# Block size and ring depth of the edge-row gather pipeline

A Trainium2 kernel in raw Bass, reviewed for correctness before it was run.

## The reference

~~~python
import numpy as np
import jax
import jax.numpy as jnp
def _softmax(x, axis=-1):
    return jax.nn.softmax(x, axis=axis)
def _gelu(x):
    return jax.nn.gelu(x, approximate=True)
def _silu(x):
    return jax.nn.silu(x)
def _sigmoid(x):
    return jax.nn.sigmoid(x)
def _layernorm(x, axis=-1, eps=1e-05):
    m = jnp.mean(x, axis=axis, keepdims=True)
    v = jnp.var(x, axis=axis, keepdims=True)
    return (x - m) / jnp.sqrt(v + eps)
def _scatter_add(tgt, idx, src, axis=0):
    return tgt.at[idx].add(src)
def _segment_sum(src, seg, n):
    return jax.ops.segment_sum(src, seg, n)
kernel_name = 'mk_gnn_resnorm_d4_gnn_r16_52db4a'
def setup_inputs(seed: int=0):
    np.random.seed(seed)
    _w = jnp.asarray
    def _rec_inputs():
        import jax
        import jax.numpy as jnp
        _gk = jax.random.key(seed)
        x = -0.000202 + 1 * jax.random.normal(jax.random.fold_in(_gk, 1), (6250, 64), jnp.float32)
        src = jax.random.randint(jax.random.fold_in(_gk, 2), (200000,), 0, 6250, jnp.int32)
        dst = jax.random.randint(jax.random.fold_in(_gk, 3), (200000,), 0, 6250, jnp.int32)
        _o = jnp.argsort(dst, stable=True)
        src = src[_o]
        dst = dst[_o]
        edge_attr_32 = 0.000189758 + 1.00013 * jax.random.normal(jax.random.fold_in(_gk, 12), (200000, 32), jnp.float32)
        edge_weight = jax.random.uniform(jax.random.fold_in(_gk, 14), (200000,), jnp.float32, 0.0, 0.999999)
        return (x, src, dst, edge_attr_32, edge_weight)
    x, src, dst, edge_attr_32, edge_weight = _rec_inputs()
    def _L0_gnn_setup():
        import jax, jax.numpy as jnp
        import numpy as np
        N, E, H, F = (6250, 62500, 4, 64)
        D_IN = 64
        def _gat_conv(x, src, dst, W, al, ar, b, act):
            z = (x @ W).reshape(N, H, F)
            el = jnp.sum(z * al, axis=-1)
            er = jnp.sum(z * ar, axis=-1)
            e = jax.nn.leaky_relu(el[src] + er[dst], 0.2)
            m = jax.ops.segment_max(e, dst, num_segments=N)
            ex = jnp.exp(e - m[dst])
            s = jax.ops.segment_sum(ex, dst, num_segments=N)
            alpha = ex / s[dst]
            msg = z[src] * alpha[..., None]
            out = jax.ops.segment_sum(msg, dst, num_segments=N) + b
            return act(out)
        key = jax.random.key(seed)
        ks = jax.random.split(key, 12)
        sc_in = 1.0 / np.sqrt(D_IN)
        sc_f = 1.0 / np.sqrt(F)
        return {'x': jax.random.normal(ks[0], (N, D_IN), jnp.float32), 'src': jax.random.randint(ks[1], (E,), 0, N, jnp.int32), 'dst': jax.random.randint(ks[2], (E,), 0, N, jnp.int32), 'W1': jax.random.normal(ks[3], (D_IN, H * F), jnp.float32) * sc_in, 'al1': jax.random.normal(ks[4], (H, F), jnp.float32) * sc_f, 'ar1': jax.random.normal(ks[5], (H, F), jnp.float32) * sc_f, 'b1': jnp.zeros((H, F), jnp.float32), 'W2': jax.random.normal(ks[6], (F, H * F), jnp.float32) * sc_f, 'al2': jax.random.normal(ks[7], (H, F), jnp.float32) * sc_f, 'ar2': jax.random.normal(ks[8], (H, F), jnp.float32) * sc_f, 'b2': jnp.zeros((H, F), jnp.float32)}
    _L0_gnn_all = _L0_gnn_setup()
    _L0_gnn_in = {k: v for k, v in _L0_gnn_all.items() if k in ('W1', 'al1', 'ar1', 'b1', 'W2', 'al2', 'ar2', 'b2')}
    del _L0_gnn_all
    def _L1_gnn_setup():
        import jax, jax.numpy as jnp
        import numpy as np
        N = 6250
        E = 100000
        D_IN = 64
        D_OUT = 64
        N_LAYERS = 3
        def gcn_conv(x, W, b, src, dst, ew):
            n = x.shape[0]
            loop = jnp.arange(n)
            src2 = jnp.concatenate([src, loop])
            dst2 = jnp.concatenate([dst, loop])
            ew2 = jnp.concatenate([ew, jnp.ones((n,), dtype=x.dtype)])
            deg = jax.ops.segment_sum(ew2, dst2, num_segments=n)
            dinv = jnp.where(deg > 0, jax.lax.rsqrt(deg), 0.0)
            norm = dinv[src2] * ew2 * dinv[dst2]
            h = x @ W
            msg = h[src2] * norm[:, None]
            out = jax.ops.segment_sum(msg, dst2, num_segments=n)
            return out + b
        key = jax.random.key(seed)
        ks = jax.random.split(key, 12)
        x = jax.random.normal(ks[0], (N, D_IN), dtype=jnp.float32)
        edge_index = jax.random.randint(ks[1], (2, E), 0, N, dtype=jnp.int64)
        edge_attr = jax.random.uniform(ks[2], (E,), dtype=jnp.float32)
        W0 = jax.random.normal(ks[3], (D_IN, D_OUT), dtype=jnp.float32) / np.sqrt(D_IN)
        b0 = jnp.zeros((D_OUT,), dtype=jnp.float32)
        W1 = jax.random.normal(ks[4], (D_OUT, D_OUT), dtype=jnp.float32) / np.sqrt(D_OUT)
        b1 = jnp.zeros((D_OUT,), dtype=jnp.float32)
        W2 = jax.random.normal(ks[5], (D_OUT, D_OUT), dtype=jnp.float32) / np.sqrt(D_OUT)
        b2 = jnp.zeros((D_OUT,), dtype=jnp.float32)
        d_cat = D_IN + N_LAYERS * D_OUT
        Wf = jax.random.normal(ks[6], (d_cat, D_OUT), dtype=jnp.float32) / np.sqrt(d_cat)
        bf = jnp.zeros((D_OUT,), dtype=jnp.float32)
        return {'x': x, 'edge_index': edge_index, 'edge_attr': edge_attr, 'W0': W0, 'b0': b0, 'W1': W1, 'b1': b1, 'W2': W2, 'b2': b2, 'Wf': Wf, 'bf': bf}
    _L1_gnn_all = _L1_gnn_setup()
    _L1_gnn_in = {k: v for k, v in _L1_gnn_all.items() if k in ('W0', 'b0', 'W1', 'b1', 'W2', 'b2', 'Wf', 'bf')}
    del _L1_gnn_all
    def _L2_gnn_setup():
        import jax, jax.numpy as jnp
        import numpy as np
        N_NODES = 3125
        N_EDGES = 50000
        D_FEAT = 64
        key = jax.random.key(seed)
        k1, k2 = jax.random.split(key)
        x = jax.random.normal(k1, (N_NODES, D_FEAT), dtype=jnp.float32)
        edge_index = jax.random.randint(k2, (2, N_EDGES), 0, N_NODES, dtype=jnp.int64)
        return {'x': x, 'edge_index': edge_index}
    _L2_gnn_all = _L2_gnn_setup()
    _L2_gnn_in = {k: v for k, v in _L2_gnn_all.items() if k in ()}
    del _L2_gnn_all
    def _L3_gnn_setup():
        import jax, jax.numpy as jnp
        import numpy as np
        EPS = 1e-05
        def _egnn_conv(x, src, dst, edge_attr_emb_src, W, b, bias, n_nodes):
            h = x @ W + b
            msg = h[src] + edge_attr_emb_src
            agg = jax.ops.segment_sum(msg, dst, num_segments=n_nodes) + h
            return jax.nn.relu(agg) + bias
        def _batchnorm(x, gamma, beta):
            mu = jnp.mean(x, axis=0)
            var = jnp.var(x, axis=0)
            return (x - mu) * jax.lax.rsqrt(var + EPS) * gamma + beta
        key = jax.random.key(seed)
        ks = jax.random.split(key, 20)
        N, E, F, ED, H = (6250, 100000, 64, 32, 64)
        inp = {'x': jax.random.normal(ks[0], (N, F), dtype=jnp.float32), 'edge_index': jax.random.randint(ks[1], (2, E), 0, N, dtype=jnp.int64), 'edge_attr': jax.random.normal(ks[2], (E, ED), dtype=jnp.float32), 'W1': jax.random.normal(ks[3], (F, H), dtype=jnp.float32) * (1.0 / np.sqrt(F)), 'b1': jax.random.normal(ks[4], (H,), dtype=jnp.float32) * 0.01, 'We1': jax.random.normal(ks[5], (ED, H), dtype=jnp.float32) * (1.0 / np.sqrt(ED)), 'be1': jax.random.normal(ks[6], (H,), dtype=jnp.float32) * 0.01, 'bias1': jnp.zeros((H,), dtype=jnp.float32), 'W2': jax.random.normal(ks[7], (H, H), dtype=jnp.float32) * (1.0 / np.sqrt(H)), 'b2': jax.random.normal(ks[8], (H,), dtype=jnp.float32) * 0.01, 'We2': jax.random.normal(ks[9], (ED, H), dtype=jnp.float32) * (1.0 / np.sqrt(ED)), 'be2': jax.random.normal(ks[10], (H,), dtype=jnp.float32) * 0.01, 'bias2': jnp.zeros((H,), dtype=jnp.float32), 'g1': jnp.ones((H,), dtype=jnp.float32), 'beta1': jnp.zeros((H,), dtype=jnp.float32), 'g2': jnp.ones((H,), dtype=jnp.float32), 'beta2': jnp.zeros((H,), dtype=jnp.float32)}
        return inp
    _L3_gnn_all = _L3_gnn_setup()
    _L3_gnn_in = {k: v for k, v in _L3_gnn_all.items() if k in ('W1', 'b1', 'We1', 'be1', 'bias1', 'W2', 'b2', 'We2', 'be2', 'bias2', 'g1', 'beta1', 'g2', 'beta2')}
    del _L3_gnn_all
    return {'x': x, 'src': src, 'dst': dst, 'edge_attr_32': edge_attr_32, 'edge_weight': edge_weight, 'L0_gnn_W1': _L0_gnn_in['W1'], 'L0_gnn_al1': _L0_gnn_in['al1'], 'L0_gnn_ar1': _L0_gnn_in['ar1'], 'L0_gnn_b1': _L0_gnn_in['b1'], 'L0_gnn_W2': _L0_gnn_in['W2'], 'L0_gnn_al2': _L0_gnn_in['al2'], 'L0_gnn_ar2': _L0_gnn_in['ar2'], 'L0_gnn_b2': _L0_gnn_in['b2'], 'L1_gnn_W0': _L1_gnn_in['W0'], 'L1_gnn_b0': _L1_gnn_in['b0'], 'L1_gnn_W1': _L1_gnn_in['W1'], 'L1_gnn_b1': _L1_gnn_in['b1'], 'L1_gnn_W2': _L1_gnn_in['W2'], 'L1_gnn_b2': _L1_gnn_in['b2'], 'L1_gnn_Wf': _L1_gnn_in['Wf'], 'L1_gnn_bf': _L1_gnn_in['bf'], 'L3_gnn_W1': _L3_gnn_in['W1'], 'L3_gnn_b1': _L3_gnn_in['b1'], 'L3_gnn_We1': _L3_gnn_in['We1'], 'L3_gnn_be1': _L3_gnn_in['be1'], 'L3_gnn_bias1': _L3_gnn_in['bias1'], 'L3_gnn_W2': _L3_gnn_in['W2'], 'L3_gnn_b2': _L3_gnn_in['b2'], 'L3_gnn_We2': _L3_gnn_in['We2'], 'L3_gnn_be2': _L3_gnn_in['be2'], 'L3_gnn_bias2': _L3_gnn_in['bias2'], 'L3_gnn_g1': _L3_gnn_in['g1'], 'L3_gnn_beta1': _L3_gnn_in['beta1'], 'L3_gnn_g2': _L3_gnn_in['g2'], 'L3_gnn_beta2': _L3_gnn_in['beta2']}
def reference(x, src, dst, edge_attr_32, edge_weight, L0_gnn_W1, L0_gnn_al1, L0_gnn_ar1, L0_gnn_b1, L0_gnn_W2, L0_gnn_al2, L0_gnn_ar2, L0_gnn_b2, L1_gnn_W0, L1_gnn_b0, L1_gnn_W1, L1_gnn_b1, L1_gnn_W2, L1_gnn_b2, L1_gnn_Wf, L1_gnn_bf, L3_gnn_W1, L3_gnn_b1, L3_gnn_We1, L3_gnn_be1, L3_gnn_bias1, L3_gnn_W2, L3_gnn_b2, L3_gnn_We2, L3_gnn_be2, L3_gnn_bias2, L3_gnn_g1, L3_gnn_beta1, L3_gnn_g2, L3_gnn_beta2):
    import jax
    import jax.numpy as jnp
    def _L0_gnn_ref(x, src, dst, W1, al1, ar1, b1, W2, al2, ar2, b2):
        import jax, jax.numpy as jnp
        import numpy as np
        N, E, H, F = (6250, 62500, 4, 64)
        D_IN = 64
        def _gat_conv(x, src, dst, W, al, ar, b, act):
            z = (x @ W).reshape(N, H, F)
            el = jnp.sum(z * al, axis=-1)
            er = jnp.sum(z * ar, axis=-1)
            e = jax.nn.leaky_relu(el[src] + er[dst], 0.2)
            m = jax.ops.segment_max(e, dst, num_segments=N)
            ex = jnp.exp(e - m[dst])
            s = jax.ops.segment_sum(ex, dst, num_segments=N)
            alpha = ex / s[dst]
            msg = z[src] * alpha[..., None]
            out = jax.ops.segment_sum(msg, dst, num_segments=N) + b
            return act(out)
        h = _gat_conv(x, src, dst, W1, al1, ar1, b1, jnp.tanh)
        h = h.mean(axis=-2)
        h = _gat_conv(h, src, dst, W2, al2, ar2, b2, lambda v: v)
        return h.mean(axis=-2)
    def _L1_gnn_ref(x, edge_index, edge_attr, W0, b0, W1, b1, W2, b2, Wf, bf):
        import jax, jax.numpy as jnp
        import numpy as np
        N = 6250
        E = 100000
        D_IN = 64
        D_OUT = 64
        N_LAYERS = 3
        def gcn_conv(x, W, b, src, dst, ew):
            n = x.shape[0]
            loop = jnp.arange(n)
            src2 = jnp.concatenate([src, loop])
            dst2 = jnp.concatenate([dst, loop])
            ew2 = jnp.concatenate([ew, jnp.ones((n,), dtype=x.dtype)])
            deg = jax.ops.segment_sum(ew2, dst2, num_segments=n)
            dinv = jnp.where(deg > 0, jax.lax.rsqrt(deg), 0.0)
            norm = dinv[src2] * ew2 * dinv[dst2]
            h = x @ W
            msg = h[src2] * norm[:, None]
            out = jax.ops.segment_sum(msg, dst2, num_segments=n)
            return out + b
        src, dst = (edge_index[0], edge_index[1])
        xs = [x]
        for W, b in ((W0, b0), (W1, b1), (W2, b2)):
            xs.append(jax.nn.relu(gcn_conv(xs[-1], W, b, src, dst, edge_attr)))
        h = jnp.concatenate(xs, axis=-1)
        return h @ Wf + bf
    def _L2_gnn_ref(x, edge_index):
        import jax, jax.numpy as jnp
        import numpy as np
        N_NODES = 3125
        N_EDGES = 50000
        D_FEAT = 64
        src, dst = (edge_index[0], edge_index[1])
        msg = x[src]
        out = jax.ops.segment_sum(msg, dst, num_segments=x.shape[0])
        return out
    def _L3_gnn_ref(x, edge_index, edge_attr, W1, b1, We1, be1, bias1, W2, b2, We2, be2, bias2, g1, beta1, g2, beta2):
        import jax, jax.numpy as jnp
        import numpy as np
        EPS = 1e-05
        def _egnn_conv(x, src, dst, edge_attr_emb_src, W, b, bias, n_nodes):
            h = x @ W + b
            msg = h[src] + edge_attr_emb_src
            agg = jax.ops.segment_sum(msg, dst, num_segments=n_nodes) + h
            return jax.nn.relu(agg) + bias
        def _batchnorm(x, gamma, beta):
            mu = jnp.mean(x, axis=0)
            var = jnp.var(x, axis=0)
            return (x - mu) * jax.lax.rsqrt(var + EPS) * gamma + beta
        N = x.shape[0]
        src, dst = (edge_index[0], edge_index[1])
        ea1 = edge_attr @ We1 + be1
        h = _egnn_conv(x, src, dst, ea1, W1, b1, bias1, N)
        h = _batchnorm(h, g1, beta1)
        ea2 = edge_attr @ We2 + be2
        h = _egnn_conv(h, src, dst, ea2, W2, b2, bias2, N)
        h = _batchnorm(h, g2, beta2)
        return h
    edge_index = jnp.stack([src, dst])
    x = _layernorm(x + _L0_gnn_ref(x, src, dst, L0_gnn_W1, L0_gnn_al1, L0_gnn_ar1, L0_gnn_b1, L0_gnn_W2, L0_gnn_al2, L0_gnn_ar2, L0_gnn_b2), axis=-1)
    x = _layernorm(x + _L1_gnn_ref(x, edge_index, edge_weight, L1_gnn_W0, L1_gnn_b0, L1_gnn_W1, L1_gnn_b1, L1_gnn_W2, L1_gnn_b2, L1_gnn_Wf, L1_gnn_bf), axis=-1)
    x = _layernorm(x + _L2_gnn_ref(x, edge_index), axis=-1)
    x = _layernorm(x + _L3_gnn_ref(x, edge_index, edge_attr_32, L3_gnn_W1, L3_gnn_b1, L3_gnn_We1, L3_gnn_be1, L3_gnn_bias1, L3_gnn_W2, L3_gnn_b2, L3_gnn_We2, L3_gnn_be2, L3_gnn_bias2, L3_gnn_g1, L3_gnn_beta1, L3_gnn_g2, L3_gnn_beta2), axis=-1)
    return x
_drawn_inputs = setup_inputs
def setup_inputs(seed=0):
    import zlib
    import numpy as np
    out = dict(_drawn_inputs(seed))
    spreads = {'L0_gnn_b1': (0.0, 0.1),
     'L0_gnn_b2': (0.0, 0.1),
     'L1_gnn_b0': (0.0, 0.1),
     'L1_gnn_b1': (0.0, 0.1),
     'L1_gnn_b2': (0.0, 0.1),
     'L1_gnn_bf': (0.0, 0.1),
     'L3_gnn_bias1': (0.0, 0.8),
     'L3_gnn_bias2': (0.0, 0.8),
     'L3_gnn_g1': (1.0, 0.2),
     'L3_gnn_beta1': (0.0, 0.1),
     'L3_gnn_g2': (1.0, 0.2),
     'L3_gnn_beta2': (0.0, 0.1)}
    factors = {'L0_gnn_ar1': 8.0,
     'L0_gnn_al2': 6.185,
     'L0_gnn_ar2': 8.0,
     'L3_gnn_b1': 3.343,
     'L3_gnn_b2': 2.966,
     'L3_gnn_be2': 2.742}
    for name, (base, spread) in spreads.items():
        noise = np.random.default_rng([zlib.crc32(name.encode()), seed]).standard_normal(out[name].shape)
        drawn = base * np.exp(spread * noise) if base else spread * noise
        out[name] = jnp.asarray(drawn.astype(out[name].dtype))
    for name, factor in factors.items():
        out[name] = (out[name] * factor).astype(out[name].dtype)
    return out
~~~

## The kernel before

This version passed the check below.

Parts that the change does not touch are left out, as marked.

~~~python
import math
import numpy as np
import concourse.bass as bass
from concourse import mybir
from contextlib import ExitStack
F32 = mybir.dt.float32
I32 = mybir.dt.int32
F16 = mybir.dt.float16
BF16 = mybir.dt.bfloat16
ALU = mybir.AluOpType
ACT = mybir.ActivationFunctionType
AX = mybir.AxisListType
N = 6250
E = 200000
F = 64
H = 4
ED = 32
P = 128
EC = 1568
EP = P * EC
WN = 10
WG = 5
NG = 5
GN = WN * WG
BN = GN * NG
NT = BN // 2
T = N // NT
B = N // BN
NW = N // WN
NGR = N // GN
CH = 3
CAP = CH * P
WH = H * WN
TW = 3
KEY = 510
KPN = KEY // WN
REC = 5
XC = F + 1 + H
EF = ED + 2
EC3 = CH * EF
AGG = F + 1
QC = 1 + 2 * F
GS = 3
OHS = 5
KILO = 1024
TH = T // 2
NSL = 3
UNIT = 6
LOW = 2048.0
TQ = -(-WG * WH // 32)
EWS = 512.0
XTOP = 14
BK = 16
BLK = P * BK
NBLK = EP // BLK
RING = 3
LEAD = 6
HEAD = 16
STEPS = 8
BQ = 32
IDX = 4
AHEAD_IDX = 2
PER_BLOCK = STEPS * NGR // NBLK
BIG = 1.0e30
RND = 12582912.0
LN_EPS = 1e-05
BN_EPS = 1e-05
def build(nc, a):
    ctx = ExitStack()
    with ctx:
        def dram(name, shape, dt=F32):
            return nc.dram_tensor(name, shape, dt, kind="Internal").ap()
        def sem(name):
            return ctx.enter_context(nc.semaphore(name))
        rec_d = dram("rec_d", [EP, REC])
        max_d = dram("max_d", [1, NW * WH])
        table_d = [dram(f"table{i}_d", [N, XC]) for i in range(2)]
        er_d = dram("er_d", [N, H])
        msg_d = dram("msg_d", [EP, XC])
        agg_d = dram("agg_d", [AGG, H, N])
        adj_w_d = dram("adj_w_d", [NGR, P, 2, 2, TH, GN], F16)
        adj_c_d = dram("adj_c_d", [NGR, P, T, GN], F16)
        adj_k_d = dram("adj_k_d", [NGR, P, T, GN], F16)
        ptr_d = dram("ptr_d", [1, NW + 1])
        items_d = dram("items_d", [4, NW], I32)
        ptri_d = dram("ptri_d", [1, NW + 1], I32)
        need_d = dram("need_d", [1, NW], I32)
        pace_d = dram("pace_d", [2, NBLK], I32)
        SB = 53000
        arena = ctx.enter_context(nc.sbuf_tensor("arena", [P, SB], F32))
        top = [0]
        def at(off, parts, *dims):
            n = int(np.prod(dims))
            assert off + n <= SB, (off, n)
            v = arena[0:parts, off:off + n]
            if len(dims) == 1:
                return v
            names = "abcde"[:len(dims)]
            return v.rearrange(f"p ({' '.join(names)}) -> p {' '.join(names)}",
                               **{names[i]: dims[i] for i in range(1, len(dims))})
        def new(parts, *dims):
            off = top[0]
            top[0] += (int(np.prod(dims)) + 7) // 8 * 8
            return at(off, parts, *dims)
        x_sb = new(NT, T, F)
        dinv = new(NT, T)
        ident = new(P, P)
        ones = new(P, P)
        iota_wn = new(P, WN)
        iota_key = new(P, T * WN // 2).bitcast(F16)
        iota_lo = new(P, P // 2).bitcast(F16)
        n_items = new(1, 1).bitcast(I32)
        ews = new(P, 4)
        seg_off = top[0]
        seg_t = new(EF, N)
        nover, cum, offv = (at(seg_off + i * 640, NT, NW) for i in range(3))
        lists = arena[P - 1:P, seg_off + 1920:seg_off + 1920 + 6 * 640 + 2 * NBLK].bitcast(I32)
        group_row = lists[:, 0:NGR * (WG + 1)].rearrange("p (g k) -> p g k", k=WG + 1)
        items = lists[:, 768:768 + 4 * NW]
        pace_row = lists[:, 6 * 640:6 * 640 + 2 * NBLK].rearrange("p (l j) -> p l j", j=NBLK)
        small_off = top[0]
        win_node = new(P, NW)
        fixed = top[0]
        xt_off = top[0]
        xt = new(NT, T, XC)
        ring = at(xt_off, P, RING, BK * XC)
        row_idx = new(P, EC).bitcast(I32)
        er_sb = new(NT, T, H)
        wgat = new(AGG, H, AGG)
        vw = new(F, 2, 2 * H)
        vw_two = new(P, 4 * H)
        tiny = new(AGG, 1)
        rec_sl = new(P, NG, WG, CH * REC)
        ef_sl = new(P, 3, WG, CH * EF)
        rows_top = top[0]
        rows_sl = new(P, NG, WG, CH, XC)
        er_sl = new(P, NG, GN * H)
        ckey = new(P, NG, WG * CH)
        cdl = new(P, WG * CH)
        coh = new(P, NG, WG * CH, WN)
        pen = new(P, WG * CH, WN)
        lg = new(P, WG, CH, WN, H)
        top_e = new(P, TQ * BQ)
        top_q = new(P, TQ * BQ)
        top_w = new(P, P // BQ, TQ)
        top_p, top_r = top_w[:, 0], top_w[0:BQ]
        top_m = new(P, TQ)
        top_b = new(P, 2, TQ * BQ)
        top_s = new(TW * WH, 2)
        diag = new(TW * WH, 2, TW * WH)
        gd = new(P, GS, WG * CH, WH)
        grh = new(P, NG, WG * CH, WH)
        gst = new(AGG, H, BN)
        srec = new(NT, 2 * H)
        yv = new(NT, 2 * H, F)
        hm = new(NT, 2, F)
        hT = new(2 * F, NT)
        xt_two = new(NT, 2, XC)
        top_o = new(P, 3, WH)
        ov_agg = new(AGG, WH)
        oh_top = top[0]
        col_oh = new(P, OHS, CH, T * WN // 2).bitcast(F16)
        row_oh = new(P, OHS, CH, 3, P // 2).bitcast(F16)
        over = top[0]
        stage_w = new(P, 3, 2 * T * GN // 2).bitcast(F16).rearrange("p s (h l t n) -> p s h l t n", h=2, l=2, n=GN)
        stage_c = new(P, 3, T * GN // 2).bitcast(F16).rearrange("p s (t n) -> p s t n", n=GN)
        assert top[0] <= SB, top[0]
        wv = at(oh_top, F, 2, H * F)
        alr = at(oh_top + 2 * H * F, F, 4, H * F)
        vprod = at(oh_top + 6 * H * F, F, 4, H * F)
        over_stage = over
        top[0] = oh_top + 10 * H * F
        rec_all = new(P, EC, REC)
        tmp = [at(rows_top + i * EC, P, EC) for i in range(3)] + [new(P, EC)]
        src_idx = new(P, EC).bitcast(I32)
        part = new(P, EC // 2).bitcast(F16)
        ptrb = new(NT, NW + 1)
        iota_nw = new(NT, NW)
        onesw = new(NT, NW)
        needf = new(NT, 5)
        need_i = new(NT, 5).bitcast(I32)
        pace_f = new(NBLK, 2)
        pace_i = new(NBLK, 2).bitcast(I32)
        kid = new(NT, 5)
        itf = new(NT, 4, 5)
        iti = new(NT, 4, 5).bitcast(I32)
        ptr_i = new(NT, 5).bitcast(I32)
        itw = new(NT, 5)
        assert top[0] <= SB, top[0]
        top[0] = rows_top + 3 * EC
        heads = new(NT, EC)
        heads_f = new(NT, EC)
        junk = heads
        thr = new(NT, 5)
        cnt = new(NT, 5)
        rowi = new(NT, 5).bitcast(I32)
        rowd = new(NT, 5, P).bitcast(I32)
        rowf = new(NT, 5, P)
        cnt2 = new(NT, 5)
        ptr_f = new(NT, 5)
        ptr_end = new(1, 1)
        assert top[0] <= oh_top, (top[0], oh_top)
        xT_sb = at(seg_off, F, N)
        over = over_stage
        ov_w = at(over, P, T * WN).bitcast(F16).rearrange("p (h l t n) -> p h l t n", h=2, l=2, n=WN)
        ov_sw = at(over + 3300, P, T * WN)
        ov_c = at(over + 500, P, T * WN // 2).bitcast(F16)
        ov_k = at(over + 750, P, T * WN // 2).bitcast(F16)
        ov_sum = at(over + 1000, P, T * WN)
        ov_kf = at(over + 1500, P, T * WN)
        zeros = at(over + 2000, P, T * GN // 2).bitcast(F16)
        top[0] = small_off
        own_w = new(NT, P // 2).bitcast(F16)
        own_c = new(NT, P // 2).bitcast(F16)
        scl = new(P, 6, 2)
        xmax = new(P, 4)
        xd = new(NT, 2, 2, F)
        xd_hl = new(NT, 2, 2 * F).bitcast(F16).rearrange("p b (t f) -> p b t f", f=2 * F)
        aggs = new(2 * F, BN)
        assert top[0] - small_off >= NW
        wcc = new(2 * F, 3, F)
        wconv = new(2 * F, 3, F)
        wf = new(F, 4, F)
        we = new(EF, QC)
        bconv = new(P, 12, F)
        bsum = new(EF, 2, 2 * F)
        yc = new(NT, 2, F)
        yd = new(NT, 3, F)
        yT = new(F, 2, BN)
        stat = new(NT, 8, F)
        colm = new(NT, 4, T)
        top[0] = max(top[0], fixed)
        hout = new(NT, T, F)
        per_node = new(NT, T, QC)
        xin_off = top[0]
        xin = new(NT, T, F)
        x_alt = at(xin_off, NT, T, F).bitcast(F16)
        low_off = top[0]
        facc = new(NT, T, F)
        x_two = new(NT, T, F).bitcast(F16)
        sq = new(NT, T, F)
        x_one = new(NT, T, F).bitcast(F16)
        slot_off = [top[0] + i * (NG * T * GN // 2 + 6) for i in range(2)]
        top[0] += 2 * (NG * T * GN // 2 + 6)
        def weight_slot(off):
            return at(off, P, NG * T * GN // 2).bitcast(F16).rearrange("p (g l t n) -> p g l t n", g=NG, l=2, n=GN)
        def count_slot(off):
            return at(off, P, NG * T * GN // 2).bitcast(F16).rearrange("p (g t n) -> p g t n", g=NG, n=GN)
        w_slots = [weight_slot(o) for o in (slot_off[0], slot_off[1], seg_off)]
        c_slots = [count_slot(o) for o in (slot_off[0], slot_off[1], low_off)]
        extra = at(seg_off, 2 * F, N)
        assert top[0] <= SB, top[0]
        bank = [ctx.enter_context(nc.psum_tensor(f"bank{i}", [P, 512], F32)) for i in range(8)]
        def bc(ap, axis, n):
            v = ap.unsqueeze(axis)
            shape = list(v.shape)
            shape[axis] = n
            return v.to_broadcast(shape)
        S = {}
# ... lines 260 to 277 left out
        rec_used = [sem(f"rec_used{i}") for i in range(NG)]
        gathered = [sem(f"gathered{i}") for i in range(RING)]
        msg_stored = [sem(f"msg_stored{i}") for i in range(RING)]
        rows_loaded = [sem(f"rows_loaded{i}") for i in range(NG)]
        er_loaded = {g: sem(f"er_loaded{g}") for g in (0, 2)}
# ... lines 283 to 345 left out
        PREP = {name: i + 1 for i, name in enumerate(("wgat_cleared", "v_made", "ptr_rows_wanted", "ew_max", "ew_top", "idx_made", "ptr_made", "rec_made", "items_made", "pace_made"))}
        def prep_sync(sp):
# ... lines 348 to 359 left out
            sp.wait_ge(s("prep_step"), PREP["rec_made"])
            sp.dma_start(rec_d.rearrange("(j p c) f -> p j (c f)", p=P, c=BK), rec_all.rearrange("p (j c) f -> p j (c f)", c=BK)).then_inc(s("rec_stored"), 16)
            sp.wait_ge(s("items_out"), 64)
            sp.dma_start(ptrb, ptr_d.to_broadcast([NT, NW + 1])).then_inc(s("ptr_back"), 16)
# ... lines 364 to 444 left out
        NG_PAR = ((NG + 1) // 2, NG // 2)
        ADJ = (tuple(range(0, NG, 2)), tuple(range(1, NG, 2)))
        ADJ_BASE = (0, B * len(ADJ[0]))
# ... lines 448 to 474 left out
        STD_AFTER = 5
        TOP_AFTER = 12
        LOW_AFTER = 20
# ... lines 478 to 497 left out
        CUTS = 1
        STORES = 16 * 6 * CUTS
        def stage_stores(layer, b, slot):
            return b * STORES + STORES * sum(B for l in range(layer) if slot < len(ADJ[l]))
        LOADS = 16 * WG
        ROWS = 16 * WG
        ER_PART = {0: 2, 2: 3}
        AHEAD = 1
# ... lines 506 to 591 left out
        CONV_W = 16 * (6 + 4 + 1 + 12 + 6)
# ... lines 593 to 660 left out
        def blocks_pool(pool, layer):
            g_ = nc.gpsimd
            uses_before = [layer * len(range(i, NBLK, RING)) for i in range(RING)]
            def store(j):
                i, uses = j % RING, j // RING + uses_before[j % RING]
                pool.wait_ge(gathered[i], (uses + 1) * (16 * BK))
                g_.dma_start(msg_d[j * BLK:(j + 1) * BLK, :].rearrange("(p k) f -> p (k f)", k=BK), ring[:, i]).then_inc(msg_stored[i], 16)
            def ready(j):
                i, uses = j % RING, j // RING + uses_before[j % RING]
                pool.wait_ge(msg_stored[i], (uses + 1) * 16)
                pool.sem_inc(s("msg_ready"), 1)
            def block(j):
                i = j % RING
                if j >= RING or layer:
                    place = pool.value_load(pace_row[0:1, layer, j:j + 1], min_val=1, max_val=HEAD + 2 * NGR * STEPS + PER_BLOCK)
                for k in range(BK):
                    if (j >= RING or layer) and k % 2 == 0:
                        wait_reg(pool, s("dve_step"), place + k * PER_BLOCK // BK)
                    g_.indirect_dma_start(ring[:, i, k * XC:(k + 1) * XC], None, table_d[layer], bass.IndirectOffsetOnAxis(
                        ap=row_idx[:, j * BK + k:j * BK + k + 1], axis=0)).then_inc(gathered[i], 16)
                    if j and k == BK // 8:
                        store(j - 1)
                    if j and k == BK // 2:
                        ready(j - 1)
            pool.wait_ge(s("table_stored"), 16 + 16 * B * layer)
# ... lines 686 to 689 left out
            for j in range(NBLK):
                if layer == 0 and j == RING:
                    pool.wait_ge(s("items_back"), 32)
                block(j)
# ... lines 694 to 1212 left out
        LN_BLOCKS = 3
# ... lines 1214 to 1918 left out
_OUT = ((N, F), "float32")
def kernel(**inputs):
# ... lines 1921 to 1933 left out
    def blocks(v):
        return np.ascontiguousarray(v.reshape(NBLK, P, BK).transpose(1, 0, 2)).reshape(P, EC)
    g["src"] = blocks(src)
    g["dst_blocks"] = blocks(dst)
# ... lines 1938 to 1943 left out
    for k, v in g.items():
        arrays[f"in_{k}"] = v
        aps[k] = nc.dram_tensor(f"in_{k}", v.shape, mybir.dt.from_np(v.dtype), kind="ExternalInput").ap()
    aps["out"] = nc.dram_tensor("out_0", _OUT[0], F32, kind="ExternalOutput").ap()
# ... lines 1948 to 1951 left out
~~~

## The change

The change makes the edge-row gather pipeline coarser. Each block grows from 16 to 28 gathered columns per partition, so the 1568 columns split into 56 blocks instead of 98. There are then fewer, larger stores to `msg_d` and fewer pacing points. The ring drops from three slots to two because each slot is larger and a block is stored and confirmed while the next one is being gathered.

~~~diff
--- before.py
+++ after.py
@@ -49,12 +49,12 @@
 LOW = 2048.0
 TQ = -(-WG * WH // 32)
 EWS = 512.0
 XTOP = 14
-BK = 16
+BK = 28
 BLK = P * BK
 NBLK = EP // BLK
-RING = 3
+RING = 2
 LEAD = 6
 HEAD = 16
 STEPS = 8
 BQ = 32
~~~

## The check

The check is the build for the chip, then a run in the instruction-level simulator with its race detector on. The run must end, and the outputs must be finite and agree with the reference within bounds. The ways it can end:

A. it passes
B. a data race: two accesses to the same memory (SBUF, PSUM or DRAM) that nothing orders, a PSUM bank conflict among them
C. a semaphore race: a wait that different increments can meet, or an increment or clear that is not ordered with a wait and can change what the wait sees
D. deadlock or hang: instructions wait on each other for ever, whether the build finds the cycle, the simulator stops, or the run times out
E. NaN or inf turns up in an output or on the way
F. wrong values: finite, but they differ from the reference by more than the check allows
G. a read of memory that was never written or still holds another tile's data, or an access out of bounds
H. the build refuses the kernel: no space, an operand or instruction that the hardware rules do not allow, or a check of the builder such as low-precision accumulation
I. the chip stops the program with an error

## The review, before the run

**Derived constants.** `EC` = 1568 = 56 · 28, so `BLK` = 3584, `NBLK` = 56 and `EP` divides exactly. `PER_BLOCK` becomes 1000 // 56 = 17, and `BK // 8` = 3 and `BK // 2` = 14 are distinct trips. `pace_f` needs 56 partitions and `lists` shrinks with `NBLK`. All of these are safe.

**Edge order.** The host `blocks(v)`, the `rec_d` store with `c=BK` and the `msg_d` store with `k=BK` all use the same (block, partition, column) order. They stay consistent.

**Slot reuse with two slots.** Block j fills slot j % 2, last used by block j−2. During block j−1, `store(j - 1)` issues that earlier block's store at k = 3, and `ready(j - 1)` waits for `msg_stored` at k = 14. Both precede block j in Pool's program order, so two slots suffice.

**Semaphore counts.** Each fill of a slot gives `gathered[i]` 28 · 16 = 448, and the wait is `(uses + 1) * (16 * BK)`. `uses_before` is 28 per layer for either slot, so the last value is 56 · 448 = 25088. Each block adds 16 to `msg_stored`. The counts match.

**Pacing.** Blocks 0 and 1 of layer 0 do not wait on `dve_step`. The `items_back` wait moves to j = 2 and still precedes the first `value_load`. The largest offset is 26 · 17 // 28 = 15 steps. The pace formula is not shown, so a stall cannot be wholly excluded.

**Ring memory: the place that deserves the least trust.** The ring has no allocation of its own:

`xt = new(NT, T, XC)`
`ring = at(xt_off, P, RING, BK * XC)`
`row_idx = new(P, EC).bitcast(I32)`

With `T` = 50 and `XC` = 69, `xt` takes 3450 words, which `new` rounds up to 3456. `row_idx` therefore starts at `xt_off + 3456`.

- Before the change the ring took 3 · 16 · 69 = 3312 words and fitted.
- After it the ring takes 2 · 28 · 69 = 3864 words and runs 408 words into `row_idx`.
- `at` asserts only `off + n <= SB`, and `top` does not advance for the ring, so no visible check compares the two.

`row_idx` is live throughout both layers, because every gather reads its offsets from `row_idx[:, j * BK + k:j * BK + k + 1]`.

Slot 1 covers words 1932 to 3863. In block 1, the gather at k = 22 writes words 3450 to 3518, of which 3456 to 3518 are `row_idx` columns 0 to 62. Its own offset column is 28 + 22 = 50, inside that range. The gather at k = 23 reads column 51, which k = 22 is writing.

Nothing separates the two. In block 1 the gathers at k = 22 and k = 23 are issued back to back, and `gathered[1]` is first waited on in `store(1)`, during block 2. Block 1 has no `dve_step` wait either. The DMA page of the Trainium skill says that a shared queue does not order a DMA's read after an earlier DMA's write; only the completion semaphore does. This is an unordered write and read of the same SBUF words.

The gathers at k = 23 to 27 overwrite columns up to 407, which hold the indices for all of blocks 2 to 13 and part of block 14. Once the rows land, float bit patterns act as row numbers into a table of 6250 rows. A value near 1.0 reads as about 10^9, and the call has no bounds argument. If the run went on, it would make an out-of-range access or fetch wrong rows.

The race comes earlier: the conflicting access is the very next gather after the first overlapping write. An out-of-range index would be the first report only if the detector ignored the offset operand or reported after the run. An unseen assertion on the ring's size would turn this into a build refusal.

**Other space.** The total arena layout does not depend on `BK` or `RING` except in tiny arrays, so running out of SBUF is not a concern. PSUM is untouched.

Chances: A 3%, B 64%, C 2%, D 4%, E 2%, F 5%, G 14%, H 5%, I 1%.

Forecast: B

## The result

The version failed with a data race.

~~~text
RaceCondition: Single-core race (core 0)
WRITE(arena) without proper synchronization with prior op READ(arena) that updates gathered1 to 80, but this WRITE only waited on gathered1 >= 64. The current op is SDMA packets on SWDGE queue 0 (qPoolDynamic) engines 0,1,2,3,4,5,6,7,8,9,10,11,12,13,14,15 (#56 on engine 0).
Prior Instruction I-5547 :  PL DMACopy out=[dt.float32@arena_set+12960:[[53000, 128], [1, 69]]] in=[dt.float32@table0_d_set:[[69, 6250], [1, 69]], dt.int32@arena_set+14240:[[53000, 128], [1, 1]], R[Pool_last_index_5545]] queue=qPoolDynamic mode=Copy oob_is_err=True cce_op=AluOpType.bypass single_packet=False ant_dge_precooked=False  update:S[gathered1]+=16
Current Instruction I-5603 :  PL DMACopy out=[dt.float32@arena_set+14202:[[53000, 128], [1, 69]]] in=[dt.float32@table0_d_set:[[69, 6250], [1, 69]], dt.int32@arena_set+14258:[[53000, 128], [1, 1]], R[Pool_last_index_5601]] queue=qPoolDynamic mode=Copy oob_is_err=True cce_op=AluOpType.bypass single_packet=False ant_dge_precooked=False  update:S[gathered1]+=16
~~~

## The repair

A later version passed the same check. Against the failing version:

~~~diff
--- before.py
+++ after.py
@@ -118,18 +118,19 @@
         group_row = lists[:, 0:NGR * (WG + 1)].rearrange("p (g k) -> p g k", k=WG + 1)
         items = lists[:, 768:768 + 4 * NW]
         pace_row = lists[:, 6 * 640:6 * 640 + 2 * NBLK].rearrange("p (l j) -> p l j", j=NBLK)
         small_off = top[0]
         win_node = new(P, NW)
         fixed = top[0]
         xt_off = top[0]
         xt = new(NT, T, XC)
         ring = at(xt_off, P, RING, BK * XC)
+        top[0] = max(top[0], xt_off + RING * BK * XC)
         row_idx = new(P, EC).bitcast(I32)
         er_sb = new(NT, T, H)
         wgat = new(AGG, H, AGG)
         vw = new(F, 2, 2 * H)
         vw_two = new(P, 4 * H)
         tiny = new(AGG, 1)
         rec_sl = new(P, NG, WG, CH * REC)
         ef_sl = new(P, 3, WG, CH * EF)
         rows_top = top[0]
~~~

## Why

**The fault.** `BK = 28` and `RING = 2` make the ring 2 · 28 · 69 = 3864 words. It is only a view over another buffer:

`xt = new(NT, T, XC)`
`ring = at(xt_off, P, RING, BK * XC)`
`row_idx = new(P, EC).bitcast(I32)`

`xt` takes 50 · 69 = 3450 words, rounded up to 3456, and `row_idx` starts right after it. The old ring, 3312 words, fitted. The new one overlaps the first 408 words of `row_idx`. `at` asserts only `off + n <= SB`, so the build accepts the overlap.

**From the lines to the message.** Both reported operations update `gathered1`, so they fill slot 1. The prior one brings it to 80 = 5 · 16, the fifth gather on that slot. That is block 1 of layer 0, k = 4, which reads index column 28 + 4 = 32.

Its index address is 14240, so `row_idx` starts at 14208 and `xt_off` is 10752. Slot 1 starts at 10752 + 1932 = 12684. The prior output, 12684 + 4 · 69 = 12960, agrees.

The current operation writes at 14202 = 12684 + 22 · 69, so it is k = 22 of the same block. Its index address, 14258, is column 50, which also agrees. It writes words 14202 to 14270, of which 14208 to 14270 are index columns 0 to 62. Column 32 is among them, so its write conflicts with the prior gather's index read.

**Why 64.** No printed line waits for `gathered1` at 64. The likely source is indirect. `store(0)` is issued after the gather at k = 3, and `ready(0)` waits for that store at k = 14. The Trainium skill's DMA page says a completion increment lands only after earlier writes of the same SDMA engine, so that wait covers gathers 0 to 3, which is 4 · 16 = 64. Block 0's index reads are covered by the `gathered[0]` wait in `store(0)`. Column 32, read at k = 4, is then the first index read in doubt. This is an inference that fits the numbers; the message does not state it.

**The repair.** `top[0] = max(top[0], xt_off + RING * BK * XC)` makes the allocator step past the whole ring. `row_idx` then starts at 10752 + 3864 = 14616, one word past slot 1's last word, and the buffers allocated directly after it move up with it. The ring and the indices no longer share a word.

This is a cure: it removes the overlap and adds no wait. `BK`, `RING`, the store points and the semaphore arithmetic stay as they were, and the later version passed. The diff holds no unrelated line.

**Not settled.** A version with only an added wait is not run. By the arithmetic it would still lose index columns that later blocks need. What the simulator would have reported next is also not run.

## On a chip

Yes, by the code's arithmetic: block 1 overwrites index columns 0 to 407, so blocks 2 to 13 and part of block 14, and, if no line left out rewrites them, the same columns in the next layer, would gather with float bit patterns as row numbers. From the gather at k = 4 of block 2 on, which follows the `gathered[1]` wait in `store(1)`, that damage does not depend on timing, although harm from the particular pair reported would need the earlier index read to be late. How a chip treats the out-of-range indices is not shown.

## The review in hindsight

The review was right, and the deciding step was comparing the ring's new 3864 words with the 3456 that `xt` reserves, then asking what `new` places next. It also named the trip, k = 22 of block 1, and the columns 0 to 62 that the tool's addresses confirm.

One real flaw is the pair. It wrote that "the conflicting access is the very next gather after the first overlapping write", looking for later reads of overwritten indices and not for earlier ones. The tool reported the opposite direction: the write at k = 22 against the index read of k = 4, already issued and not known to be complete. The same range, columns 0 to 62, contains column 32, so listing the earlier reads still open at k = 22 would have found it. The class was unaffected.

## What to carry to other kernels

When a size constant changes, recompute the extent of every view laid by offset over another buffer, and compare it with what the allocator reserved, not only with the end of the arena. Then name the next allocation and check whether it is live. For an overlapping write, test both directions: reads issued earlier and not known to be complete, as well as reads that come later. If the memory truly overlaps while both buffers hold live data, separate the buffers; a wait alone would not keep the overwritten data.
